# A change to a kernel

A Trainium2 kernel in Tile for eight cores. Each change is traced through the code before it is run; then its result is given, and at the end why.

## The inputs

From the reference program:

~~~python
kernel_name = 'mk_audio_tower_d1_tok_audfeat512_r4_466a31'
~~~

The reference program's inputs, by name, type and shape, before any split over the cores:

~~~text
x: bfloat16 [8, 750, 128]
L0_tok_W1: bfloat16 [128, 512]
L0_tok_b1: bfloat16 [512]
L0_tok_W2: bfloat16 [512, 512]
L0_tok_b2: bfloat16 [512]
L0_tok_W3: bfloat16 [512, 1]
L0_tok_b3: bfloat16 [1]
L0_attn_norm_w: bfloat16 [1, 1, 128]
L0_attn_w_qkv: bfloat16 [128, 1536]
L0_attn_mem_kv: bfloat16 [2, 8, 64, 8]
L0_attn_w_out: bfloat16 [512, 128]
L0_attn_b_out: bfloat16 [128]
L0_attn_out_norm_w: bfloat16 [1, 1, 128]
L0_ffn_switch_w: bfloat16 [16, 128]
L0_ffn_switch_b: bfloat16 [16]
L0_ffn_expert_w: bfloat16 [16, 128, 128]
L0_ffn_expert_b: bfloat16 [16, 128]
~~~

## The kernel

This version passes the check below.

~~~python
import numpy as np
import ml_dtypes
import concourse.bass as bass
import concourse.tile as tile
from concourse import mybir
from concourse.libnrt import PhysicalAddress, get_dma_mask_from_physical, logical_to_physical_core_id
F32 = mybir.dt.float32
BF16 = mybir.dt.bfloat16
AF = mybir.ActivationFunctionType
OP = mybir.AluOpType
AX = mybir.AxisListType
T, C, H, G, E = 750, 128, 512, 375, 16
NJ, NI, P = 6, 3, 125
CAP = 225.0
LN2 = float(np.log(2.0))
ALL = ("core_a", "core_b", "hbm")
ENG = 8
FOLD = 5
def _to_rank0(arm):
    dst = logical_to_physical_core_id(arm.logical - arm.logical % 8, arm.node_id_4, trn_type="TRN2")
    free = get_dma_mask_from_physical(arm.pa.phys, dst)
    engines = [e for e in range(16) if free >> e & 1][-ENG:]
    assert len(engines) == ENG and dst // 8 == arm.pa.phys // 8
    return PhysicalAddress.from_phys(dst), sum(1 << e for e in engines)
def input_shard_spec():
    return {"x": (ALL, None, None)}
def _consts():
    bf = ml_dtypes.bfloat16
    k = np.arange(128)
    ident = np.eye(128)
    tstrict = (k[:, None] < k[None, :]).astype(np.float64)
    tincl = (k[:, None] <= k[None, :]).astype(np.float64)
    e8t = np.stack([(2 * m + k[:, None] // 64 == np.arange(8)[None, :]) for m in range(4)], axis=1).reshape(128, 32)
    e8 = np.zeros((128, 512))
    e8[0:8] = np.arange(512)[None, :] // 64 == np.arange(8)[:, None]
    ones = np.ones((128, 128))
    rev = np.broadcast_to(np.concatenate([15.0 - np.arange(E), 3.0 - np.arange(E) // 4]), (128, 2 * E))
    tok = FOLD * (k % (P // FOLD)) + k // (P // FOLD)
    tperm = (tok[:, None] < tok[None, :]).astype(np.float64)
    cb = np.concatenate([tstrict, tincl, ones, ones / 128.0, 8.0 * e8t, e8, rev, -ident, tperm], axis=1).astype(bf)
    r = np.arange(8)
    before = (r[None, :, None] < r[:, None, None]) * np.ones((1, 1, 128))
    return cb, before.astype(np.float32).reshape(64, 128)
def kernel(tc, ins, outs):
    nc = tc.nc
    x = ins["x"]
    out = outs[0]
    cbn, befn = _consts()
    cb_d = nc.inline_tensor(cbn, name="cbf")
    bef_d = nc.inline_tensor(befn, name="cbef")
    ET = mybir.EngineType
    order = {ET.PE, ET.Activation, ET.DVE, ET.SP, ET.Pool}
    with tc.sbuf_pool(name="const", bufs=1) as cp, tc.sbuf_pool(name="work", bufs=1) as wp, tc.manual_schedule(engines=order):
        def sb(shape, dt, name):
            return wp.tile(shape, dt, name=name)
        nc.scalar.preload_act_table_set("gelu_and_others")
        xs = cp.tile([P, NJ, C], BF16, name="xs")
        xv = x[0].rearrange("(p j) c -> p j c", j=NJ)
        nc.sync.dma_start(out=xs[:, 0:3], in_=xv[:, 0:3])
        diag = sb([128, 128], F32, "diag")
        nc.gpsimd.iota(diag[:], pattern=[[-1, 128]], base=0, channel_multiplier=1, allow_small_or_imprecise_dtypes=True)
        b1r = cp.tile([4, 128], BF16, name="b1r")
        nc.gpsimd.dma_start(out=b1r[:], in_=ins["L0_tok_b1"].rearrange("(a b) -> a b", a=4))
        w1 = cp.tile([C, H], BF16, name="w1")
        nc.scalar.dma_start(out=w1[:], in_=ins["L0_tok_W1"][:])
        nc.sync.dma_start(out=xs[:, 3:6], in_=xv[:, 3:6])
        w2 = cp.tile([128, 4, H], BF16, name="w2")
        w2v = ins["L0_tok_W2"].rearrange("(k p) n -> p k n", p=128)
        nc.sync.dma_start(out=w2[:, 0:2], in_=w2v[:, 0:2])
        nc.sync.dma_start(out=w2[:, 2:4], in_=w2v[:, 2:4])
        smA = cp.tile([8, 128], BF16, name="smA")
        nc.scalar.dma_start(out=smA[0:4], in_=ins["L0_tok_b2"].rearrange("(a b) -> a b", a=4))
        nc.sync.dma_start(out=smA[4:8], in_=ins["L0_tok_W3"].rearrange("(a b) o -> a (b o)", a=4))
        warm = sb([128, 512], BF16, "warm")
        nc.vector.memset(warm[:], 0.0)
        identt = cp.tile([128, 128], BF16, name="identt")
        nc.vector.tensor_scalar(out=identt[:], in0=diag[:], scalar1=0.0, scalar2=None, op0=OP.is_equal)
        ident = identt[:]
        xsh = cp.tile([P, 1, C], BF16, name="xsh")
        nc.vector.memset(xsh[:], 0.0)
        nc.gpsimd.dma_start(out=xsh[0:P - 1], in_=x[0, NJ:].rearrange("(p j) c -> p j c", j=NJ)[:, 0:1])
        cb = cp.tile([128, cbn.shape[1]], BF16, name="cb")
        nc.sync.dma_start(out=cb[:], in_=cb_d[:])
        smB = cp.tile([17, 128], BF16, name="smB")
        nc.gpsimd.dma_start(out=smB[0:1], in_=ins["L0_attn_norm_w"][0])
        nc.gpsimd.dma_start(out=smB[1:17], in_=ins["L0_ffn_switch_w"][:])
        b3 = cp.tile([P, 1], BF16, name="b3")
        nc.gpsimd.dma_start(out=b3[:], in_=ins["L0_tok_b3"].rearrange("(a o) -> a o", a=1).broadcast_to([P, 1]))
        wqkv = cp.tile([C, 1536], BF16, name="wqkv")
        nc.sync.dma_start(out=wqkv[:], in_=ins["L0_attn_w_qkv"][:])
        mem = cp.tile([128, 2, 4, 8], BF16, name="mem")
        nc.gpsimd.dma_start(out=mem[:], in_=ins["L0_attn_mem_kv"].rearrange("t (m h) c n -> (h c) t m n", h=2))
        wout = cp.tile([128, 4, C], BF16, name="wout")
        nc.sync.dma_start(out=wout[:], in_=ins["L0_attn_w_out"].rearrange("(m p) o -> p m o", p=128))
        wob = cp.tile([128, C], BF16, name="wob")
        nc.gpsimd.dma_start(out=wob[:], in_=ins["L0_attn_out_norm_w"][0].broadcast_to([128, C]))
        bout = cp.tile([128, C], BF16, name="bout")
        sbias = cp.tile([128, E], BF16, name="sbias")
        eb = cp.tile([128, C], BF16, name="eb")
        for t in (bout, sbias, eb):
            nc.vector.memset(t[:], 0.0)
        nc.gpsimd.dma_start(out=bout[0:1], in_=ins["L0_attn_b_out"].rearrange("(a o) -> a o", a=1))
        nc.gpsimd.dma_start(out=sbias[0:1], in_=ins["L0_ffn_switch_b"].rearrange("(a o) -> a o", a=1))
        nc.gpsimd.dma_start(out=eb[0:E], in_=ins["L0_ffn_expert_b"][:])
        ew = cp.tile([128, E, C], BF16, name="ew")
        nc.sync.dma_start(out=ew[:], in_=ins["L0_ffn_expert_w"].rearrange("e f d -> f e d"))
        pid = nc.sync.partition_id()
        bef = cp.tile([128, 128], F32, name="bef")
        nc.vector.memset(bef[:], 0.0)
        nc.sync.dma_start(out=bef[0:8], in_=bef_d[bass.ds(pid * 8, 8), :])
        tstr = cb[:, 0:128]
        tinc = cb[:, 128:256]
        ones = cb[:, 256:384]
        ones128 = cb[:, 384:512]
        e8t = cb[:, 512:544].rearrange("p (m h) -> p m h", m=4)
        e8 = cb[:, 544:1056]
        rev2 = cb[0:P, 1056:1088].rearrange("p (a e) -> p a e", a=2)
        rev = cb[0:P, 1056:1072]
        nident = cb[:, 1088:1216]
        tperm = cb[:, 1216:1344]
        ngv = sb([P, G], F32, "ngv")
        nc.gpsimd.iota(ngv[:], pattern=[[-P, NI], [-1, FOLD], [-FOLD, P // FOLD]], base=0, channel_multiplier=0, allow_small_or_imprecise_dtypes=True)
        tstr_f = sb([P, P], F32, "tstr_f")
        ones375_f = sb([P, P], F32, "ones375_f")
        nc.gpsimd.memset(ones375_f[:], 1.0 / 375.0)
        nc.gpsimd.tensor_copy(out=tstr_f[:], in_=tstr[0:P, 0:P])
        hb3 = sb([P, 1], F32, "hb3")
        nc.gpsimd.tensor_scalar(out=hb3[:], in0=b3[:], scalar1=0.5, scalar2=None, op0=OP.mult)
        eps5 = sb([P, 1], F32, "eps5")
        nc.gpsimd.memset(eps5[:], 1e-5)
        two = sb([128, 1], BF16, "two")
        nc.gpsimd.memset(two[:], float(NJ * P) / G)
        six = sb([P, 1], F32, "six")
        nc.gpsimd.iota(six[:], pattern=[[0, 1]], base=0, channel_multiplier=NJ, allow_small_or_imprecise_dtypes=True)
        onej = sb([P, NJ], F32, "onej")
        nc.gpsimd.memset(onej[:], 1.0)
        xn = sb([128, 384], BF16, "xn")
        nc.gpsimd.memset(xn[:], 0.0)
        mvp = sb([128, 4, 128], BF16, "mvp")
        nc.gpsimd.memset(mvp[:], 0.0)
        nc.gpsimd.tensor_copy(out=mvp[:, :, 119:127], in_=mem[:, 1])
        bd = sb([128, 4, 128], BF16, "bd")
        nc.gpsimd.memset(bd[:], 0.0)
        nqT = sb([128, G], BF16, "nqT")
        nc.gpsimd.memset(nqT[:], 0.0)
        rqA = sb([128, G], BF16, "rqA")
        nc.gpsimd.memset(rqA[:], 0.0)
        rqB = sb([128, G], BF16, "rqB")
        nc.gpsimd.memset(rqB[:], 0.0)
        every = [sb([P // FOLD, 8, FOLD, C], BF16, "every%d" % i) for i in range(NI)]
        ekT = sb([128, 4, 384], BF16, "ekT")
        nc.gpsimd.memset(ekT[:], 0.0)
        bow = sb([128, C], BF16, "bow")
        nc.gpsimd.tensor_tensor(out=bow[:], in0=bout[:], in1=wob[:], op=OP.mult)
        call = sb([128, E], F32, "call")
        nc.gpsimd.memset(call[:], 0.0)
        ohT = sb([128, NI, 128], BF16, "ohT")
        nc.gpsimd.memset(ohT[:], 0.0)
        xT = sb([C, NJ, P], BF16, "xT")
        b1T = sb([128, 4], F32, "b1T")
        b2T = sb([128, 4], F32, "b2T")
        w3T = sb([128, 4], BF16, "w3T")
        w3f = sb([128, 4], F32, "w3f")
        swT = sb([128, 16], BF16, "swT")
        nw = sb([128, 1], F32, "nw")
        h1 = sb([128, 4, 2, G], BF16, "h1")
        h2 = sb([128, 4, 2, G], BF16, "h2")
        xneg = sb([P, C], BF16, "xneg")
        xc = sb([P, NJ + 1, C], BF16, "xc")
        xcneg = sb([P, NJ, C], BF16, "xcneg")
        ewT = sb([128, E, C], BF16, "ewT")
        ewd = sb([128, 12, C], BF16, "ewd")
        mu = sb([P, NJ], F32, "mu")
        mu7 = sb([P, 1], F32, "mu7")
        wq2 = sb([C, 1536], BF16, "wq2")
        h2v = h2[:].rearrange("h k s q -> h k (s q)")
        rsum = sb([P, 1], F32, "rsum")
        acc = sb([128, G], F32, "acc")
        accb = sb([128, G], BF16, "accb")
        th = sb([P, NJ], F32, "th")
        with tc.psum_pool(name="ps1", bufs=1, reuse_waits="tile") as pp:
            def ring(name, shape=[128, 512], dt=F32):
                return pp.tile(shape, dt, name=name, tag="p", bufs=7)
            wps = ring("wps")
            def fill(n, w=512):
                for _ in range(n):
                    nc.tensor.matmul(wps[:, 0:w], lhsT=warm[:, 0:128], rhs=warm[:, 0:w], start=True, stop=True)
            xTf = xT[:].rearrange("c j p -> c (j p)")
            def xtr(s):
                xps = ring("xps%d" % s, [C, 3, 128], BF16)
                for j in range(3):
                    nc.tensor.transpose(xps[:, j, 0:P], xs[:, 3 * s + j, :], ident[0:P, 0:P])
                nc.vector.tensor_copy(out=xT[:, 3 * s:3 * s + 3], in_=xps[:, :, 0:P])
            def small(src, n, k):
                t = pp.tile([128, 32], BF16, name="sm%d" % k, tag="sm", bufs=1)
                nc.tensor.transpose(t[:, 0:n], src[:], ident[0:n, 0:n])
                return t
            def l1(m, s):
                hp = ring("hp%d%d" % (m, s))
                nc.tensor.matmul(hp[:, 0:G], lhsT=w1[:, m * 128:(m + 1) * 128], rhs=xTf[:, s * G:(s + 1) * G], start=True, stop=True)
                nc.scalar.activation(out=h1[:, m, s], in_=hp[:, 0:G], func=AF.Gelu, bias=b1T[:, m:m + 1])
            q = {}
            def l2(m, s, ks=range(4)):
                if (m, s) not in q:
                    q[m, s] = ring("hq%d%d" % (m, s))
                for k in ks:
                    nc.tensor.matmul(q[m, s][:, 0:G], lhsT=w2[:, k, m * 128:(m + 1) * 128], rhs=h1[:, k, s], start=(k == 0), stop=(k == 3))
            def g2(m, s):
                nc.scalar.activation(out=h2[:, m, s], in_=q[m, s][:, 0:G], func=AF.Gelu, bias=b2T[:, m:m + 1])
            fill(4)
            xtr(0)
            t = small(b1r, 4, 0)
            nc.vector.tensor_copy(out=b1T[:], in_=t[:, 0:4])
            l1(0, 0)
            l1(1, 0)
            xtr(1)
            l1(2, 0)
            l1(3, 0)
            l1(0, 1)
            l2(0, 0, (0, 1))
            l1(1, 1)
            l2(1, 0, (0, 1))
            l1(2, 1)
            l1(3, 1)
            t = small(smA, 8, 1)
            nc.vector.tensor_copy(out=b2T[:], in_=t[:, 0:4])
            nc.vector.tensor_copy(out=w3f[:], in_=t[:, 4:8])
            nc.vector.tensor_copy(out=w3T[:], in_=t[:, 4:8])
            nc.vector.tensor_reduce(out=mu[:], in_=xs[:], axis=AX.X, op=OP.add)
            nc.vector.tensor_scalar(out=mu[:], in0=mu[:], scalar1=1.0 / C, scalar2=None, op0=OP.mult)
            l2(0, 0, (2, 3))
            g2(0, 0)
            l2(1, 0, (2, 3))
            g2(1, 0)
            l2(2, 0)
            g2(2, 0)
            l2(3, 0)
            g2(3, 0)
            l2(0, 1)
            g2(0, 1)
            nc.vector.tensor_scalar(out=acc[:], in0=h2[:, 0, 0], scalar1=w3f[:, 0:1], scalar2=None, op0=OP.mult)
            for k in (1, 2, 3):
                nc.vector.scalar_tensor_tensor(out=accb[:] if k == 3 else acc[:], in0=h2[:, k, 0], scalar=w3f[:, k:k + 1], in1=acc[:], op0=OP.mult, op1=OP.add)
            for j in range(NJ):
                nc.vector.tensor_scalar(out=xc[:, j], in0=xs[:, j], scalar1=mu[:, j:j + 1], scalar2=None, op0=OP.subtract)
            nc.vector.tensor_reduce(out=mu7[:], in_=xsh[:], axis=AX.X, op=OP.add)
            nc.vector.tensor_scalar(out=mu7[:], in0=mu7[:], scalar1=1.0 / C, scalar2=None, op0=OP.mult)
            nc.vector.tensor_scalar(out=xc[:, NJ], in0=xsh[:, 0], scalar1=mu7[:], scalar2=None, op0=OP.subtract)
            nc.vector.tensor_scalar(out=xcneg[:], in0=xc[:, 1:], scalar1=-1.0, scalar2=None, op0=OP.mult)
            nc.vector.tensor_scalar(out=xneg[:], in0=xsh[:, 0], scalar1=-1.0, scalar2=None, op0=OP.mult)
            for m in (1, 2, 3):
                l2(m, 1)
                g2(m, 1)
            lp = ring("lp")
            for j in range(3):
                nc.tensor.matmul(lp[0:P, j:j + 1], lhsT=accb[:, j * P:(j + 1) * P], rhs=ones[:, 0:1], start=(j == 0), stop=True, skip_group_check=True)
            for k in range(4):
                for j in range(3, NJ):
                    nc.tensor.matmul(lp[0:P, j:j + 1], lhsT=h2v[:, k, j * P:(j + 1) * P], rhs=w3T[:, k:k + 1], start=False, stop=(k == 3), skip_group_check=True)
            nc.scalar.activation(out=th[:], in_=lp[0:P, 0:NJ], func=AF.Tanh, bias=hb3[:], scale=0.5, accum_out=rsum[:])
        pfx = sb([P, NJ], F32, "pfx")
        cs = sb([P, NJ], F32, "cs")
        rt = sb([P, 1], F32, "rt")
        fb = sb([P, NJ, G], BF16, "fb")
        fd = sb([P, NJ, G], BF16, "fd")
        hn = sb([P, NI, C], F32, "hn")
        sq = sb([128, G], BF16, "sq")
        rs = sb([128, G], F32, "rs")
        lnv = sb([128, G], F32, "lnv")
        negk = sb([128, 4], F32, "negk")
        negq = sb([P, NI, 8], BF16, "negq")
        ek = sb([128, 4, 3, 128], BF16, "ek")
        vb = sb([128, 3, 512], BF16, "vb")
        eq = sb([128, 4, G], BF16, "eq")
        qn = sb([128, 4, G], BF16, "qn")
        rqn = sb([P, NI, 8], BF16, "rqn")
        mm = sb([128, 4, C], BF16, "mm")
        mmw = sb([128, 4, C], BF16, "mmw")
        ksum = sb([128, 4], F32, "ksum")
        rk = sb([128, 4], F32, "rk")
        with tc.psum_pool(name="ps2", bufs=1, reuse_waits="tile") as pp:
            def bank(b, shape, dt=F32, name="t"):
                return pp.tile(shape, dt, name=name, tag="b%d" % b)
            def fill2(b, n):
                ft = bank(b, [128, 512], name="ft")
                for _ in range(n):
                    nc.tensor.matmul(ft[:], lhsT=warm[:, 0:128], rhs=warm[:], start=True, stop=True)
            tot = bank(2, [P, 2], name="tot")
            op_ = bank(4, [P, 2], name="op_")
            hps = bank(3, [128, 512], name="hps")
            nc.tensor.matmul(tot[:, 0:1], lhsT=ones128[:, 0:P], rhs=two[:], start=True, stop=False)
            fill2(0, 2)
            for t, w in ((op_, tstr_f), (tot, ones375_f)):
                nc.tensor.matmul(t[:, 0:1], lhsT=w[:], rhs=rsum[:], start=(t is op_), stop=True)
            nc.vector.tensor_tensor_scan(out=pfx[:], data0=onej[:], data1=th[:], initial=six[:], op0=OP.add, op1=OP.add)
            fill2(5, 5)
            nc.vector.reciprocal(out=rt[:], in_=tot[:, 0:1])
            nc.vector.tensor_scalar(out=cs[:], in0=pfx[:], scalar1=op_[:, 0:1], scalar2=rt[:], op0=OP.add, op1=OP.mult)
            ffs = {}
            for j in (0, 2, 4):
                ffs[j] = sb([P, G], BF16, "ff%d" % j)
                nc.scalar.activation(out=ffs[j][:], in_=ngv[:], func=AF.Relu, bias=cs[:, j:j + 1])
            nc.scalar.preload_act_table_set("natural_log_exp_and_others")
            for j in (5, 1, 3):
                ffs[j] = sb([P, G], BF16, "ff%d" % j)
            def ff(j):
                nc.vector.tensor_scalar(out=ffs[j][:], in0=ngv[:], scalar1=cs[:, j:j + 1], scalar2=1.0, op0=OP.add, op1=OP.min)
            def clamp(j):
                if j % 2:
                    nc.vector.tensor_scalar(out=fb[:, j], in0=ffs[j][:], scalar1=0.0, scalar2=None, op0=OP.max)
                else:
                    nc.vector.tensor_scalar(out=fb[:, j], in0=ffs[j][:], scalar1=1.0, scalar2=None, op0=OP.min)
            def step(j, eng=nc.vector):
                eng.tensor_tensor(out=fd[:, j], in0=fb[:, j], in1=fb[:, j - 1], op=OP.subtract)
            def warp(w, f, st=False, sp=False):
                nc.tensor.matmul(hps[:, 0:G], lhsT=w, rhs=f, start=st, stop=sp)
            smb = bank(7, [128, 32], BF16, name="smb")
            ff(1)
            ff(3)
            clamp(1)
            warp(xcneg[:, 1], fb[:, 1], st=True)
            clamp(0)
            step(1, nc.gpsimd)
            warp(xc[:, 0], fb[:, 0])
            nc.tensor.transpose(smb[:, 0:17], smB[:], ident[0:17, 0:17])
            clamp(3)
            warp(xcneg[:, 3], fb[:, 3])
            clamp(2)
            warp(xc[:, 2], fb[:, 2])
            step(2, nc.gpsimd)
            nc.gpsimd.tensor_tensor(out=ewd[:].rearrange("f (g l) d -> f g (l d)", l=4), in0=ew[:, 0:12].rearrange("f (g l) d -> f g (l d)", l=4),
                                    in1=ew[:, 12:16].rearrange("f l d -> f (l d)").unsqueeze(1).broadcast_to([128, 3, 4 * C]), op=OP.subtract)
            ff(5)
            clamp(4)
            warp(xc[:, 4], fb[:, 4])
            warp(xc[:, 1], fd[:, 1])
            clamp(5)
            warp(xcneg[:, 5], fb[:, 5])
            step(3)
            warp(xc[:, 3], fd[:, 3])
            step(5)
            warp(xc[:, 5], fd[:, 5], sp=True)
            nc.vector.tensor_copy(out=nw[:], in_=smb[:, 0:1])
            nc.vector.tensor_copy(out=swT[:], in_=smb[:, 1:17])
            step(4)
            hnp = bank(5, [P, 512], name="hnp")
            vps = [bank((4, 6, 7)[i], [128, 128], name="vps%d" % i) for i in range(NI)]
            nc.vector.tensor_scalar(out=wq2[:], in0=wqkv[:], scalar1=nw[:], scalar2=None, op0=OP.mult)
            nats = []
            vt2 = bank(2, [128, 512], name="vt2")
            for m in range(4):
                nc.tensor.matmul(vt2[:, m * 128:(m + 1) * 128], lhsT=mvp[:, m], rhs=ident, start=(m == 0), stop=False, skip_group_check=True)
            for f, j, r in ((fb, 0, xs[:, 0]), (fb, 5, xneg[:]), (fd, 1, xs[:, 1]), (fd, 3, xs[:, 3]), (fd, 5, xs[:, 5]), (fd, 4, xs[:, 4]), (fd, 2, xs[:, 2])):
                for i in range(NI):
                    nats.append((hnp[:, i * 128:(i + 1) * 128], f[:, j, i * P:(i + 1) * P], r))
            def nat(n):
                for _ in range(n):
                    st, sp = len(nats) == 21, len(nats) <= 3
                    o, l, r = nats.pop(0)
                    nc.tensor.matmul(o, lhsT=l, rhs=r, start=st, stop=sp, skip_group_check=True)
            def ln_sq(i):
                c = slice(i * P, (i + 1) * P)
                nc.scalar.activation(out=sq[:, c], in_=hps[:, c], func=AF.Square)
                nc.tensor.matmul(vps[i][:, 0:P], lhsT=ones128, rhs=sq[:, c], start=True, stop=True)
            def ln_ln(i):
                c = slice(i * P, (i + 1) * P)
                nc.scalar.activation(out=lnv[:, c], in_=vps[i][:, 0:P], func=AF.Ln, scale=float(2.0 ** 40))
            def ln_rs(i):
                c = slice(i * P, (i + 1) * P)
                nc.scalar.activation(out=rs[:, c], in_=lnv[:, c], func=AF.Exp, scale=-0.5, bias=20.0 * LN2)
                nc.vector.scalar_tensor_tensor(out=xn[:, c], in0=rs[:, c], scalar=float(np.sqrt(128e29)), in1=hps[:, c], op0=OP.min, op1=OP.mult)
            qts = []
            def qnat(i):
                qt = bank((0, 1, 4)[i], [P, 512], name="qt%d" % i)
                nc.tensor.matmul(qt[:], lhsT=xn[:, i * P:(i + 1) * P], rhs=wq2[:, 0:512], start=True, stop=True)
                qts.append(qt)
            def qmax(i):
                nc.vector.tensor_reduce(out=negq[:, i], in_=qts[i][:].rearrange("p (h d) -> p h d", h=8), axis=AX.X, op=OP.max, negate=True)
            vts = [bank((7, 6)[t], [128, 512], name="vt%d" % t) for t in (0, 1)] + [vt2]
            def vnat(t):
                nc.tensor.matmul(vts[t][:], lhsT=xn[:, t * 128:(t + 1) * 128], rhs=wq2[:, 1024:1536], start=(t < 2), stop=True, skip_group_check=True)
            def vcopy(t):
                nc.scalar.copy(out=vb[:, t], in_=vts[t][:])
            nat(4)
            ln_sq(0)
            nat(2)
            ln_sq(1)
            nat(2)
            ln_sq(2)
            nat(13)
            ln_ln(0)
            ln_ln(1)
            ln_rs(0)
            ln_ln(2)
            ln_rs(1)
            ln_rs(2)
            nc.scalar.copy(out=hn[:].rearrange("p i c -> p (i c)"), in_=hnp[:, 0:384])
            qnat(0)
            qnat(1)
            vnat(0)
            vcopy(0)
            qnat(2)
            vnat(1)
            vcopy(1)
            for i in range(NI):
                qmax(i)
            KB = (5, 2, 6, 3)
            kts = {}
            def kmat(m):
                kt = bank(KB[m], [128, 512], name="kt%d" % m)
                nc.tensor.matmul(kt[:, 0:G], lhsT=wq2[:, 512 + m * 128:512 + (m + 1) * 128], rhs=xn[:, 0:G], start=True, stop=True)
                nc.tensor.matmul(kt[:, G:G + 8], lhsT=ident, rhs=mem[:, 0, m], start=True, stop=True)
                kts[m] = kt
            qTs = {}
            def qmat(m):
                qT = bank((1, 4, 0, 7)[m], [128, 512], name="qT%d" % m)
                qTs[m] = qT
                nc.tensor.matmul(qT[:, 0:G], lhsT=wq2[:, m * 128:(m + 1) * 128], rhs=xn[:, 0:G], start=True, stop=True)
            nqp = bank(5, [8, NI, 128], BF16, name="nqp")
            def qsub(m):
                nc.tensor.matmul(qTs[m][:, 0:G], lhsT=e8[:, m * 128:(m + 1) * 128], rhs=nqT[:], start=False, stop=True, skip_group_check=True)
            def nqt(i):
                nc.tensor.transpose(nqp[:, i, 0:P], negq[:, i], ident[0:P, 0:P])
            nqTv = nqT[0:8].rearrange("h (i p) -> h i p", i=NI)
            kmat(3)
            vnat(2)
            vcopy(2)
            nqt(0)
            nqt(1)
            qmat(2)
            qmat(3)
            nqt(2)
            nc.scalar.copy(out=nqTv[:], in_=nqp[:, :, 0:P])
            kmat(2)
            kmat(1)
            qsub(3)
            qsub(2)
            kmat(0)
            qmat(1)
            qsub(1)
            def kmax(m):
                nc.vector.tensor_reduce(out=negk[:, m:m + 1], in_=kts[m][:, 0:G + 8], axis=AX.X, op=OP.max, negate=True)
            def kexp(m):
                nc.scalar.activation(out=ekT[:, m, 0:G + 8], in_=kts[m][:, 0:G + 8], func=AF.Exp, bias=negk[:, m:m + 1], accum_out=ksum[:, m:m + 1])
            tps = {}
            def ktr(m):
                tps[m] = bank(KB[m], [128, 3, 128], BF16, name="ktp%d" % m)
                for t in range(3):
                    nc.tensor.transpose(tps[m][:, t], ekT[:, m, t * 128:(t + 1) * 128], ident)
            def kev(m):
                nc.vector.tensor_copy(out=ek[:, m], in_=tps[m][:])
            kmax(3)
            kmax(2)
            kmax(1)
            kmax(0)
            def qexp(m):
                nc.scalar.activation(out=eq[:, m], in_=qTs[m][:, 0:G], func=AF.Exp)
            kexp(3)
            qexp(3)
            qexp(2)
            qexp(1)
            rqs = (rqB, rqA)
            sns = [None, None]
            def qsum(m):
                a = m // 2
                if m % 2:
                    sns[a] = bank((1, 0)[a], [P, NI, 4], name="sn%d" % a)
                for i in range(NI):
                    nc.tensor.matmul(sns[a][:, i], lhsT=eq[:, m, i * P:(i + 1) * P], rhs=e8t[:, m, 4 * a:4 * a + 4],
                                     start=(m % 2 == 1 and i == 0), stop=(m % 2 == 0), skip_group_check=True)
            def qrec(a):
                with nc.allow_low_precision("softmax weights are bf16"):
                    nc.vector.reciprocal(out=rqn[:, :, 4 * a:4 * a + 4], in_=sns[a][:])
            def qrt(a):
                rqp = bank((1, 0)[a], [4, NI, 128], BF16, name="rqp%d" % a)
                for i in range(NI):
                    nc.tensor.transpose(rqp[:, i, 0:P], rqn[:, i, 4 * a:4 * a + 4], ident[0:P, 0:P])
                nc.vector.tensor_copy(out=rqs[a][0:4].rearrange("h (i p) -> h i p", i=NI), in_=rqp[:, :, 0:P])
            rbs = {}
            def rbm(m):
                rb = bank({3: 7, 2: 3, 1: 4, 0: 0}[m], [128, 512], name="rb%d" % m)
                rbs[m] = rb
                nc.tensor.matmul(rb[:, 0:G], lhsT=e8[:, (m % 2) * 128:(m % 2 + 1) * 128], rhs=rqs[m // 2][:], start=True, stop=True)
            def qnm(m):
                nc.vector.tensor_tensor(out=qn[:, m], in0=rbs[m][:, 0:G], in1=eq[:, m], op=OP.mult)
            qmat(0)
            qsub(0)
            qexp(0)
            kexp(2)
            kexp(1)
            kexp(0)
            qsum(3)
            qsum(2)
            qrec(1)
            ktr(3)
            kev(3)
            fill2(7, 1)
            qrt(1)
            qsum(1)
            qsum(0)
            qrec(0)
            ktr(2)
            kev(2)
            rbm(3)
            qnm(3)
            ktr(1)
            nc.scalar.copy(out=ek[:, 1], in_=tps[1][:])
            qrt(0)
            rbm(2)
            qnm(2)
            ktr(0)
            nc.scalar.copy(out=ek[:, 0], in_=tps[0][:])
            nc.vector.reciprocal(out=rk[:], in_=ksum[:])
            cts = [None, bank(6, [128, 2, 128], name="ct1")]
            mps = [bank(2, [128, 2, C], name="mp0"), None]
            def ctx(d):
                for m in (2 * d + 1, 2 * d):
                    for t in range(3):
                        nc.tensor.matmul(cts[d][:, m % 2], lhsT=vb[:, t, m * 128:(m + 1) * 128], rhs=ek[:, m, t], start=(t == 0), stop=(t == 2))
            ctx(1)
            rbm(1)
            qnm(1)
            rbm(0)
            qnm(0)
            cts[0] = bank(7, [128, 2, 128], name="ct0")
            mps[1] = bank(3, [128, 2, C], name="mp1")
            ctx(0)
            for d in (1, 0):
                nc.scalar.copy(out=bd[0:64, 2 * d:2 * d + 2, 0:64], in_=cts[d][0:64, :, 0:64])
                nc.scalar.copy(out=bd[64:128, 2 * d:2 * d + 2, 64:128], in_=cts[d][64:128, :, 64:128])
            for m in (3, 2, 1, 0):
                nc.tensor.matmul(mps[m // 2][:, m % 2], lhsT=bd[:, m], rhs=wout[:, m], start=True, stop=True)
            for m in (3, 2):
                nc.scalar.activation(out=mm[:, m], in_=mps[1][:, m % 2], func=AF.Copy, scale=rk[:, m:m + 1])
            nc.vector.tensor_tensor(out=mm[:, 0:2], in0=mps[0][:], in1=rk[:, 0:2].unsqueeze(2).broadcast_to([128, 2, C]), op=OP.mult)
            nc.vector.tensor_tensor(out=mmw[:], in0=mm[:], in1=wob[:].unsqueeze(1).broadcast_to([128, 4, C]), op=OP.mult)
            aos = [bank((4, 1, 0)[i], [P, C], name="ao%d" % i) for i in range(NI)]
            aws = [bank((5, 6, 3)[i], [P, C], name="aw%d" % i) for i in range(NI)]
            def attn(outs_, bias, w):
                for i in range(NI):
                    nc.tensor.matmul(outs_[i][:], lhsT=ones[:, 0:P], rhs=bias[:], start=True, stop=False)
                for m in (3, 2, 1, 0):
                    for i in range(NI):
                        nc.tensor.matmul(outs_[i][:], lhsT=qn[:, m, i * P:(i + 1) * P], rhs=w[:, m], start=False, stop=(m == 0))
            attn(aos, bout, mm)
            def etr(b, e0, n):
                t = bank(b, [128, n, C], BF16, name="etp%d" % e0)
                for q_ in range(n):
                    nc.tensor.transpose(t[:, q_], (ewd if e0 < 12 else ew)[:, e0 + q_], ident)
                return t
            et0 = etr(7, 12, 4)
            attn(aws, bow, mmw)
            et1 = etr(2, 0, 8)
            ss = sb([P, NI], F32, "ss")
            rs2 = sb([P, NI], F32, "rs2")
            sqs = sb([P, NI, C], BF16, "sqs")
            hr = sb([P, NI, C], F32, "hr")
            ao2 = sb([P, C], F32, "ao2")
            xf = sb([P, NI, C], BF16, "xf")
            xfT = sb([128, G], BF16, "xfT")
            st6 = sb([P, NI, 6], F32, "st6")
            mv2 = sb([P, NI, 2], F32, "mv2")
            rstd = sb([P, NI], F32, "rstd")
            xp = []
            for i in range(2):
                nc.scalar.activation(out=sqs[:, i], in_=aos[i][:], func=AF.Square, accum_out=ss[:, i:i + 1])
            nc.vector.tensor_copy(out=ao2[:], in_=aos[2][:])
            nc.vector.scalar_tensor_tensor(out=sqs[:, 2], in0=ao2[:], scalar=1.0, in1=ao2[:], op0=OP.mult, op1=OP.mult, accum_out=ss[:, 2:3])
            nc.vector.tensor_copy(out=ewT[:, 12:16], in_=et0[:])
            et2 = etr(7, 8, 4)
            nc.scalar.activation(out=rs2[:], in_=ss[:], func=AF.Ln, scale=float(2.0 ** 40))
            nc.scalar.activation(out=rs2[:], in_=rs2[:], func=AF.Exp, scale=-0.5, bias=20.0 * LN2)
            nc.scalar.copy(out=ewT[:, 0:8], in_=et1[:])
            nc.vector.tensor_scalar(out=rs2[:], in0=rs2[:], scalar1=1e12, scalar2=float(np.sqrt(128.0)), op0=OP.min, op1=OP.mult)
            def res(i):
                nc.vector.scalar_tensor_tensor(out=hr[:, i], in0=aws[i][:], scalar=rs2[:, i:i + 1], in1=hn[:, i], op0=OP.mult, op1=OP.add)
            def stat(i):
                nc.vector.bn_stats(out=st6[:, i], in_=hr[:, i])
            def aggr(i):
                nc.vector.bn_aggr(out=mv2[:, i], in_=st6[:, i])
            def rst(i, n):
                nc.scalar.activation(out=rstd[:, i:i + n], in_=mv2[:, i:i + n, 1], func=AF.Ln, bias=eps5[:])
                nc.scalar.activation(out=rstd[:, i:i + n], in_=rstd[:, i:i + n], func=AF.Exp, scale=-0.5)
            fill2(0, 7)
            xp += [bank((2, 4, 1)[i], [128, 128], BF16, name="xp%d" % i) for i in range(NI)]
            lg = [bank(0, [P, 1, E], name="lg0"), bank(5, [P, 2, E], name="lg1")]
            for n, t in enumerate(lg):
                nc.tensor.matmul(t[:], lhsT=ones[:, 0:P], rhs=sbias[:].unsqueeze(1).broadcast_to([128, n + 1, E]), start=True, stop=False, skip_group_check=True)
            res(0)
            res(1)
            stat(0)
            stat(1)
            res(2)
            aggr(0)
            aggr(1)
            rst(0, 2)
            stat(2)
            aggr(2)
            rst(2, 1)
            nc.scalar.copy(out=ewT[:, 8:12], in_=et2[:])
            for i in range(NI):
                nc.vector.tensor_scalar(out=xf[:, i], in0=hr[:, i], scalar1=mv2[:, i, 0:1], scalar2=rstd[:, i:i + 1], op0=OP.subtract, op1=OP.mult)
                nc.tensor.transpose(xp[i][:, 0:P], xf[:, i], ident[0:P, 0:P])
            nc.scalar.copy(out=xfT[:, 0:P], in_=xp[0][:, 0:P])
            nc.scalar.copy(out=xfT[:, P:2 * P], in_=xp[1][:, 0:P])
            nc.scalar.copy(out=xfT[:, 2 * P:], in_=xp[2][:, 0:P])
            def logits(i):
                nc.tensor.matmul(lg[i > 0][:, max(i - 1, 0)], lhsT=xfT[:, i * P:(i + 1) * P], rhs=swT[:], start=False, stop=True, skip_group_check=True)
            dd = [bank(b, [P, (C, C, C + NI * E)[i]], name="dd%d" % i) for i, b in enumerate((6, 3, 4))]
            def minus(i):
                nc.tensor.matmul(dd[i][:, 0:C], lhsT=nident[0:P, 0:P], rhs=xf[:, i], start=True, stop=False, skip_group_check=(i == 2))
            mx = sb([P, NI], F32, "mx")
            pr = sb([P, NI], F32, "pr")
            nmx = sb([P, NI], F32, "nmx")
            le = sb([P, NI, E], F32, "le")
            rr = sb([P, NI, 2, E], BF16, "rr")
            rg = sb([P, NI, 2], BF16, "rg")
            oh = sb([P, NI, E], BF16, "oh")
            om = sb([P, NI, 4], F32, "om")
            rev3 = rev.unsqueeze(1).broadcast_to([P, NI, E])
            cnt = sb([1, E], F32, "cnt")
            xm = sb([128, 3, G], BF16, "xm")
            ys = {}
            yp = sb([P, NI, 4, C], BF16, "yp")
            def lgi(i):
                return lg[i > 0][:, max(i - 1, 0)]
            def rank_(i):
                nc.vector.scalar_tensor_tensor(out=rr[:, i], in0=lgi(i).unsqueeze(1).broadcast_to([P, 2, E]), scalar=mx[:, i:i + 1], in1=rev2, op0=OP.is_ge, op1=OP.mult)
            def group(i):
                nc.tensor.matmul(rbp[i > 0][:, i * P:(i + 1) * P], lhsT=rg[:, i, 1:2].broadcast_to([P, 128]), rhs=ident[0:P, 0:P], start=True, stop=True)
            def mask(g, i, n=1):
                c = slice(i * P, (i + n) * P)
                nc.vector.scalar_tensor_tensor(out=xm[:, g, c], in0=rbp[i > 0][:, c], scalar=float(3 - g), in1=xfT[:, c], op0=OP.is_equal, op1=OP.mult)
            ysb = {(0, 0): 7, (1, 0): 2, (2, 0): 1, (2, 2): 0}
            def expert(i, l0=0, l1_=4, gs=(3, 0, 1, 2)):
                if (i, l0, l1_) not in ys:
                    y = bank(ysb[i, l0], [P, l1_ - l0, C], name="ys%d%d" % (i, l0))[:]
                    for l in range(l0, l1_):
                        ys[i, l] = y[:, l - l0]
                    if l1_ - l0 == 4:
                        ys[i, 2, 4] = y[:, 2:4]
                    ys[i, l0, l1_] = y
                c = slice(i * P, (i + 1) * P)
                for g in gs:
                    nc.tensor.matmul(ys[i, l0, l1_].rearrange("p l c -> p (l c)"), lhsT=xm[:, g, c] if g < 3 else xfT[:, c],
                                     rhs=ewT[:, 4 * g + l0:4 * g + l1_].rearrange("d e f -> d (e f)"), start=(g == 3), stop=(g == 2))
            base = sb([P, NI, C], F32, "base")
            pw = sb([P, NI, E], F32, "pw")
            psel = sb([P, NI], F32, "psel")
            ka = sb([P, NI], F32, "ka")
            ob = [sb([P, C], BF16, "ob%d" % i) for i in range(NI)]
            def dprod(i, l0, l1_):
                nc.vector.tensor_tensor(out=yp[:, i, l0:l1_], in0=ys[i, l0, l1_], in1=om[:, i, l0:l1_].unsqueeze(2).broadcast_to([P, l1_ - l0, C]), op=OP.mult)
            def aprod(i, l0, l1_):
                for l in range(l0, l1_):
                    nc.scalar.activation(out=yp[:, i, l], in_=ys[i, l], func=AF.Copy, scale=om[:, i, l:l + 1])
            def total(i):
                for l in range(4):
                    nc.tensor.matmul(dd[i][:, 0:C], lhsT=ident[0:P, 0:P], rhs=yp[:, i, l], start=False, stop=(l == 3), skip_group_check=(i == 2))
            def final(i):
                nc.vector.scalar_tensor_tensor(out=ob[i][:], in0=dd[i][:, 0:C], scalar=ka[:, i:i + 1], in1=base[:, i], op0=OP.mult, op1=OP.add)
            logits(0)
            nc.vector.tensor_reduce(out=mx[:, 0:1], in_=lg[0][:], axis=AX.X, op=OP.max)
            minus(0)
            minus(1)
            logits(1)
            logits(2)
            expert(0, gs=(3,))
            minus(2)
            rank_(0)
            nc.scalar.activation(out=nmx[:, 0:1], in_=mx[:, 0:1], func=AF.Copy, scale=-1.0)
            def gate(i):
                nc.scalar.activation(out=le[:, i], in_=lgi(i), func=AF.Exp, bias=nmx[:, i:i + 1], accum_out=pr[:, i:i + 1])
            gate(0)
            nc.vector.tensor_reduce(out=mx[:, 1:], in_=lg[1][:], axis=AX.X, op=OP.max)
            nc.vector.tensor_reduce(out=rg[:, 0], in_=rr[:, 0], axis=AX.X, op=OP.max)
            rank_(1)
            rank_(2)
            nc.scalar.activation(out=nmx[:, 1:], in_=mx[:, 1:], func=AF.Copy, scale=-1.0)
            gate(1)
            gate(2)
            rbp = [bank(1, [128, 512], name="rbp0"), bank(0, [128, 512], name="rbp1")]
            group(0)
            expert(1, gs=(3,))
            nc.vector.tensor_reduce(out=rg[:, 1:], in_=rr[:, 1:], axis=AX.X, op=OP.max)
            mask(0, 0)
            mask(1, 0)
            group(1)
            group(2)
            nc.vector.tensor_tensor(out=oh[:], in0=rev3, in1=rg[:, :, 0:1].broadcast_to([P, NI, E]), op=OP.is_equal)
            expert(0, gs=(0,))
            mask(2, 0)
            cps = bank(5, [1, E], name="cps")
            for i in range(NI):
                nc.tensor.matmul(cps[:], lhsT=ones[0:P, 0:1], rhs=oh[:, i], start=(i == 0), stop=(i == NI - 1))
            nc.scalar.copy(out=cnt[:], in_=cps[:])
            with tc.collective(replica_groups=[list(range(8))], shared_outs=[call[0:8]], sems=1) as cc:
                (recv,) = cc.sems
                inc = cc.remote_dma_broadcast_einops(call[0:8], cnt[:], remote_sem=recv, repeat="R p f -> S (R p) f")
                cc.wait_inc(recv, inc, acquire=[call[0:8]])
            expert(0, gs=(1, 2))
            mask(0, 1, 2)
            nc.vector.tensor_reduce(out=om[:], in_=oh[:].rearrange("p i (g l) -> p i l g", l=4), axis=AX.X, op=OP.add)
            mask(1, 1, 2)
            mask(2, 1, 2)
            nc.vector.reciprocal(out=pr[:], in_=pr[:])
            expert(2, 0, 2, gs=(3,))
            expert(1, gs=(0, 1, 2))
            aprod(0, 0, 4)
            otp = bank(5, [E, NI, 128], BF16, name="otp")
            for i in range(NI):
                nc.tensor.transpose(otp[:, i, 0:P], oh[:, i], ident[0:P, 0:P])
            dprod(1, 2, 4)
            nc.vector.tensor_copy(out=ohT[0:E, :, 0:P], in_=otp[:, :, 0:P])
            pos = dd[2][:, C:].rearrange("p (i e) -> p i e", i=NI)
            nc.tensor.matmul(pos[:], lhsT=tperm[0:P, 0:P], rhs=oh[:], start=False, stop=False, skip_group_check=True)
            nc.tensor.matmul(pos[:, 1:3], lhsT=ones[0:P, 0:P], rhs=oh[:, 0:1].broadcast_to([P, 2, E]), start=False, stop=False, skip_group_check=True)
            nc.tensor.matmul(pos[:, 2:3], lhsT=ones[0:P, 0:P], rhs=oh[:, 1:2], start=False, stop=False, skip_group_check=True)
            expert(2, 0, 2, gs=(0, 1, 2))
            nc.tensor.matmul(pos[:], lhsT=bef[:, 0:P], rhs=call[:].unsqueeze(1).broadcast_to([128, NI, E]), start=False, stop=True, skip_group_check=True)
            for i in range(NI):
                nc.tensor.matmul(dd[i][:, 0:C], lhsT=ohT[:, i, 0:P], rhs=eb[:], start=False, stop=False, skip_group_check=(i == 2))
            expert(2, 2, 4)
            for i in range(NI):
                nc.gpsimd.tensor_tensor(out=base[:, i], in0=xf[:, i], in1=pr[:, i:i + 1].broadcast_to([P, C]), op=OP.mult)
                nc.gpsimd.tensor_add(out=base[:, i], in0=base[:, i], in1=hr[:, i])
            aprod(1, 0, 2)
            nc.vector.tensor_tensor(out=pw[:], in0=pos[:], in1=oh[:], op=OP.mult)
            nc.vector.tensor_reduce(out=psel[:], in_=pw[:], axis=AX.X, op=OP.add)
            nc.vector.scalar_tensor_tensor(out=ka[:], in0=psel[:], scalar=CAP + 0.5, in1=pr[:], op0=OP.is_lt, op1=OP.mult)
            total(0)
            total(1)
            final(0)
            aprod(2, 0, 2)
            dprod(2, 2, 4)
            final(1)
            total(2)
            final(2)
            with tc.collective(replica_groups=[list(range(8))], shared_outs=[e[:] for e in every], sems=NI) as cc:
                for arm in tc.SwitchCoreId([ET.Pool, ET.SP]):
                    rank = arm.logical % 8
                    if not rank:
                        cc.wait_entry_barrier(synchronizes=[e[:] for e in every])
                    for i, recv in enumerate(cc.sems):
                        if rank:
                            dst, mask_ = _to_rank0(arm)
                            pieces = [([ob[i][f * (P // FOLD):(f + 1) * (P // FOLD)]], [bass.Dst(every[i][:, rank, f], rid=dst.rid, pnc=dst.pnc, write_sem=recv.sem)]) for f in range(FOLD)]
                            cc.remote_dma_fused([bass.RemoteDMATransfer(dma_engine_mask=mask_, pieces=pieces, alu_op=bass.HOSTGEN_ALU_COPY)])
                        else:
                            nc.gpsimd.dma_start(out=out[0, i * P:(i + 1) * P].rearrange("(q f) c -> f q c", f=FOLD), in_=ob[i][:])
                            cc.wait_inc(recv, 7 * ENG, acquire=[every[i][:]])
                            nc.sync.dma_start(out=out[1:8, i * P:(i + 1) * P].rearrange("r (q f) c -> q r (f c)", f=FOLD), in_=every[i][:, 1:8].rearrange("q r f c -> q r (f c)"))
~~~

## The check

Each version is built for the chip and then run in the instruction-level simulator with its race detector on. The run must end, and the outputs must be finite and agree with the reference within bounds. A version can fail by a data race, a semaphore race, a deadlock, NaN or inf, wrong values, a read of memory that it has not written, or a refusal by the build. The simulator fills memory that was never written with NaN and refuses most reads of bytes that still belong to an earlier tile. Tile gives a tile its slot at its first write; tiles of one tag take their slots in the order in which the code first writes them, while other ready work may be reordered; a deadlock over slots is found when the kernel is built.

## Change 1, to the kernel above

~~~diff
--- before.py
+++ after.py
@@ -716,24 +716,27 @@
             nc.tensor.matmul(pos[:], lhsT=tperm[0:P, 0:P], rhs=oh[:], start=False, stop=False, skip_group_check=True)
             nc.tensor.matmul(pos[:, 1:3], lhsT=ones[0:P, 0:P], rhs=oh[:, 0:1].broadcast_to([P, 2, E]), start=False, stop=False, skip_group_check=True)
             nc.tensor.matmul(pos[:, 2:3], lhsT=ones[0:P, 0:P], rhs=oh[:, 1:2], start=False, stop=False, skip_group_check=True)
+            nc.tensor.matmul(pos[:], lhsT=bef[:, 0:P], rhs=call[:].unsqueeze(1).broadcast_to([128, NI, E]), start=False, stop=True, skip_group_check=True)
+            def ebias(i):
+                nc.tensor.matmul(dd[i][:, 0:C], lhsT=ohT[:, i, 0:P], rhs=eb[:], start=False, stop=False, skip_group_check=(i == 2))
             expert(2, 0, 2, gs=(0, 1, 2))
-            nc.tensor.matmul(pos[:], lhsT=bef[:, 0:P], rhs=call[:].unsqueeze(1).broadcast_to([128, NI, E]), start=False, stop=True, skip_group_check=True)
-            for i in range(NI):
-                nc.tensor.matmul(dd[i][:, 0:C], lhsT=ohT[:, i, 0:P], rhs=eb[:], start=False, stop=False, skip_group_check=(i == 2))
+            ebias(0)
+            total(0)
+            ebias(1)
+            aprod(1, 0, 2)
+            total(1)
             expert(2, 2, 4)
+            ebias(2)
             for i in range(NI):
                 nc.gpsimd.tensor_tensor(out=base[:, i], in0=xf[:, i], in1=pr[:, i:i + 1].broadcast_to([P, C]), op=OP.mult)
                 nc.gpsimd.tensor_add(out=base[:, i], in0=base[:, i], in1=hr[:, i])
-            aprod(1, 0, 2)
             nc.vector.tensor_tensor(out=pw[:], in0=pos[:], in1=oh[:], op=OP.mult)
             nc.vector.tensor_reduce(out=psel[:], in_=pw[:], axis=AX.X, op=OP.add)
             nc.vector.scalar_tensor_tensor(out=ka[:], in0=psel[:], scalar=CAP + 0.5, in1=pr[:], op0=OP.is_lt, op1=OP.mult)
-            total(0)
-            total(1)
+            aprod(2, 0, 2)
             final(0)
-            aprod(2, 0, 2)
+            final(1)
             dprod(2, 2, 4)
-            final(1)
             total(2)
             final(2)
             with tc.collective(replica_groups=[list(range(8))], shared_outs=[e[:] for e in every], sems=NI) as cc:
~~~

### Trace

1. The diff, in order.
 - The `pos` matmul over `bef`/`call` moves ahead of `expert(2, 0, 2, gs=(0, 1, 2))`: PE, bank 4 in, SBUF `call` read.
 - `ebias(i)` wraps the old loop body: banks 6, 3, 4 for `dd[0..2]`, lhsT `ohT`, rhs `eb`.
 - `ebias(0)`, `total(0)`, `ebias(1)`, `aprod(1, 0, 2)`, `total(1)` now stand before `expert(2, 2, 4)`; `ebias(2)` follows it.
 - `aprod(2, 0, 2)` is written before `final(0)`, and `final(1)` before `dprod(2, 2, 4)`.
 - No tile, tag, shape or semaphore is added.

2. Can the earlier `call` read stop PE in a cycle? All five engines are in `order`, so issue follows the text. The read needs the collective, which needs `cnt` on every core. `cnt` comes from `nc.scalar.copy(out=cnt[:], in_=cps[:])`, and `cps` from three PE matmuls well above the moved line. The only compute now held behind the wait is `expert(2, 0, 2, gs=(0, 1, 2))`, `ebias`, `total` and `expert(2, 2, 4)`; none feeds `oh`, `cps` or `cnt`. No cycle.

3. Is `call` ready and fully written? Rows 0 to 127 are zeroed by `nc.gpsimd.memset(call[:], 0.0)`, rows 0 to 7 arrive under `cc.wait_inc(recv, inc, acquire=[call[0:8]])`, still textually earlier. `bef` is likewise zeroed and rows 0 to 7 loaded. The moved read keeps its edge to the acquire.

4. Does `dd[2]` keep its bits? Bank 4 holds columns 0:128 for `dd[2]` and 128:176 for `pos`, 704 bytes per partition. `minus(2)` has start=True and clears the bank's bits; the Trainium skill (PSUM) says later flagless writes overwrite clear bits and add on set ones. The order in bank 4 is `minus(2)`, `tperm` over three slots, `pos[:, 1:3]`, `pos[:, 2:3]`, `call`, `ebias(2)`, `total(2)`. No start=True matmul enters bank 4 after `minus(2)`, and `expert` targets banks 7, 2, 1 and 0. Sums are unchanged.

5. `ebias(0)` and `ebias(1)`: operands are `ohT[:, i, 0:P]` of 128 by 125 and `eb` of 128 by 128. `ohT` was zeroed by Pool and rows 0 to 15 copied from `otp` before the hunk; `eb` was zeroed and loaded. The closure resolves `dd`, `ohT`, `eb` from the enclosing scope, and is defined before its first call.

6. `total(0)` reads `yp[:, 0, 0..3]`, written by `aprod(0, 0, 4)`, l = 0, 1, 2, 3, above the hunk. It accumulates into bank 6 after `minus(0)` and `ebias(0)`, and stops at l = 3. Nothing writes `dd[0]` afterwards, since the old loop is removed: one bias each, not two.

7. `total(1)` reads `yp[:, 1, 0..3]`. Entries 2 and 3 come from `dprod(1, 2, 4)` above. Entries 0 and 1 come from `aprod(1, 0, 2)`: is it before the read? Yes, directly before `total(1)`, and the old copy lower down is deleted. Its inputs `ys[1, 0]` and `ys[1, 1]` were entered by `expert(1, gs=(3,))` and finished by `expert(1, gs=(0, 1, 2))`.

8. PE now waits at `total(1)` for ACT. ACT's preceding work is `aprod(0, 0, 4)`, needing `om` and bank 7's finished `ys`; then `aprod(1, 0, 2)`. Neither needs any PE instruction after `total(1)`. `dprod(1, 2, 4)` on DVE needs only `ys[1, 2, 4]` and `om`. The wait ends.

9. Slots: `expert(2, 2, 4)` first writes `ys22` in b0, previously `rbp1`. Its last readers are `mask(0, 1, 2)`, `mask(1, 1, 2)`, `mask(2, 1, 2)`, earlier on DVE. First-write order within tag b0 is unchanged, as only this tile is left there.

10. Bank 4 conflict: `pw` has DVE reading `pos` while PE could be adding `ebias(2)`. `ebias(2)` precedes `pw` in the text and `total(2)` follows it, on the same tile `dd[2]`, so tracked accesses order both. The PSUM page demands separation by bank; the same-tensor dependency gives it. `pw` takes one PSUM input, `pos`, and SBUF `oh`.

11. Tail: `final(0)` and `final(1)` read `ka`, `base` and stopped `dd` banks. DVE order is `ka`, `final(0)`, `final(1)`, `dprod(2, 2, 4)`, `final(2)`. `final(1)` waits on `total(1)` and Pool's `base`, neither behind `dprod(2, 2, 4)`. `total(2)` on PE follows both `aprod(2, 0, 2)` and `dprod(2, 2, 4)`; `final(2)` follows it. `aprod(2, 0, 2)` reads `ys[2, 0]`, finished by the moved expert call. `ob[i]` is still written before the output collective, whose lines are untouched.

12. Weighing: no fault was found. The riskiest new access is `total(1)` reading `yp[:, 1, 0:2]`, closed by `aprod(1, 0, 2)` placed just before it. The earlier PE wait on `call` is closed by `cnt` being independent of everything held back. The forecast is a pass.

Verdict before the run: it passes the check (chance of passing: 94 in 100).

### Result

The version passed the check.

## Why change 1 passed

A near version read memory that it had not written, or went out of bounds:

~~~text
concourse.bass_interp.WorkerFailure: Worker process crashed during simulation: 1 (exit code 1), 3 (exit code 1), 4 (exit code 1), 5 (exit code 1), 6 (exit code 1), 7 (exit code 1)
Worker 1 raised RuntimeError: Attempt to read data for sbuf tensor yp_748 (id: 115) accessed memory that's uninitialized
(The other workers' errors are in this exception's `raised`, and on stderr.)
~~~

From that version to this one:

~~~diff
--- before.py
+++ after.py
@@ -724,4 +724,5 @@
             total(0)
             ebias(1)
+            aprod(1, 0, 2)
             total(1)
             expert(2, 2, 4)
@@ -730,5 +731,4 @@
                 nc.gpsimd.tensor_tensor(out=base[:, i], in0=xf[:, i], in1=pr[:, i:i + 1].broadcast_to([P, C]), op=OP.mult)
                 nc.gpsimd.tensor_add(out=base[:, i], in0=base[:, i], in1=hr[:, i])
-            aprod(1, 0, 2)
             nc.vector.tensor_tensor(out=pw[:], in0=pos[:], in1=oh[:], op=OP.mult)
             nc.vector.tensor_reduce(out=psel[:], in_=pw[:], axis=AX.X, op=OP.add)
~~~

The order most easily lost is in the early `total(1)`. Its four matmuls read `yp[:, 1, 0]` to `yp[:, 1, 3]`. `dprod(1, 2, 4)`, above the changed lines, writes entries 2 and 3; only `aprod(1, 0, 2)` writes entries 0 and 1. The deciding rule comes from the code and the message: a read must follow, in the text, the write that it depends on. Here `aprod(1, 0, 2)` stands directly before `total(1)`, so Tile traces write before read, and PE waits for ACT.

The near version called `aprod(1, 0, 2)` only after the `base` loop. At `total(1)` no write of entries 0 and 1 had been traced, so nothing held the read back. The message names `yp_748` as uninitialized; the read is `rhs=yp[:, i, l]` in `total(1)` with l of 0 or 1, since every other entry of `yp` is written above the `total` call that reads it. The two hunks move that one line and nothing else.

The wait ends: `aprod(1, 0, 2)` needs `om` and the finished `ys[1, 0]` and `ys[1, 1]`, none of which comes from PE work after `total(1)`. The `call` read, also earlier, still follows `cc.wait_inc(recv, inc, acquire=[call[0:8]])`; that line makes this later read wait for the count. In the kernel before the change, `total(1)` came later, below `aprod(1, 0, 2)`.

On a chip. No chip run of this version is shown, and a pass in the simulator leaves that open.

The trace in hindsight. The forecast was right. Step 7 decided it: it asked who writes `yp[:, 1, 0..3]` and found `aprod(1, 0, 2)` before the read, which is the line that the near version lacked at that place. Step 8 rightly closed the new PE wait on ACT, and steps 2 and 3 the earlier `call` read.

Step 2's "only compute" is too narrow: it lists PE's work, but DVE's `pw` and ACT's `aprod(2, 0, 2)` also wait behind that read; neither feeds `cnt`, so its conclusion stands.

Step 11 has a false aside: "finished by the moved expert call". `expert(2, 0, 2, gs=(0, 1, 2))` is a context line that did not move; the `pos` matmul over `bef` and `call` moved above it. The conclusion about `ys[2, 0]` stands. The counts of 704 bytes, three `pos` slots and rows 0 to 15 of `ohT` recount correctly. No step rested on a left-out line, and no doubt was left open.

To carry over. When an accumulating reader such as `total(1)` moves earlier, list the writer of each slice that it reads and check that every one still stands above it in the text, since different engines may write different slices of one tile.
